# A change to a kernel

A Trainium2 kernel in raw Bass. Each change is traced through the code before it is run; then its result is given, and at the end why.

## The inputs

From the reference program:

~~~python
kernel_name = 'mk_lm_tower_d1_tok_ids512_r4_daef56'
~~~

The reference program's inputs, by name, type and shape:

~~~text
x: int32 [16, 256]
fside_BS_position: float32 [16, 256]
L0_tok_embeddings: float32 [3072, 128]
L0_tok_centers: float32 [3072]
L0_tok_log_variances: float32 [3072]
L0_attn_W_DQ: float32 [128, 64]
L0_attn_W_UQ: float32 [64, 256]
L0_attn_W_QR: float32 [64, 256]
L0_attn_W_DKV: float32 [128, 128]
L0_attn_W_UK: float32 [128, 64]
L0_attn_W_UV: float32 [128, 128]
L0_attn_W_KR: float32 [128, 64]
L0_attn_W_VR: float32 [128, 512]
L0_attn_W_O: float32 [512, 128]
L0_attn_q_ln_w: float32 [64]
L0_attn_kv_ln_w: float32 [128]
L0_attn_q_head_norm_w: float32 [64]
L0_attn_k_head_norm_w: float32 [64]
L0_ffn_w1: float32 [64, 128, 256]
L0_ffn_b1: float32 [64, 256]
L0_ffn_w2: float32 [64, 256, 128]
L0_ffn_b2: float32 [64, 128]
L0_ffn_router_w: float32 [128, 64]
L0_ffn_router_b: float32 [64]
~~~

## The kernel

This version passes the check below. Parts that the changes do not touch are left out, as marked.

~~~python
from contextlib import ExitStack
from dataclasses import dataclass
import numpy as np
import concourse.bass as bass
from concourse import mybir
F32 = mybir.dt.float32
F32R = mybir.dt.float32r
I32 = mybir.dt.int32
ACT = mybir.ActivationFunctionType
ALU = mybir.AluOpType
AX = mybir.AxisListType
P = 128
BATCH, SEQ, DIM = 16, 256, 128
TOKENS = BATCH * SEQ
# ... lines 15 to 19 left out
HEADS, KV, HD, DN, DR = 8, 2, 64, 32, 32
GROUP = HEADS // KV
LQ, LKV = 64, 128
EXPERTS, HIDDEN, ACTIVE = 64, 256, 42
# ... lines 24 to 28 left out
GT = 512
GROUPS = 4
SWEEP_TOKENS = GROUPS * GT
SWEEPS = TOKENS // SWEEP_TOKENS
WRING = 4
SPLIT_EARLY = 2
PARTS = 2
BLOCKS = 24
# ... lines 37 to 47 left out
LOW_AT, MIDDLE_AT, HIGH_AT = 34816, 53760, 135680
def after(eng, sem, value):
    if not isinstance(value, int) or value > 0:
        eng.wait_ge(sem, value)
def hold(eng, sem, value):
    eng.wait_ge(sem, value)
    if not isinstance(value, int):
        eng.nop(nofuse=True)
def chain(eng, sem, done):
    count = [done]
    def mark(instruction):
        instruction.then_inc(sem, 1)
        count[0] = count[0] + 1
    def settle():
        hold(eng, sem, count[0])
# ... lines 63 to 66 left out
def chained(eng, sem, done):
    return chain(eng, sem, done)[2]
def repeat(eng, step, n, body=2):
    for t in range(body):
        step(t, t)
    with eng.Fori(1, n // body) as i:
        for b in range(body):
            step(i * body + b, b)
# ... lines 75 to 81 stand in the diff
    with ExitStack() as whole:
        scattered = whole.enter_context(nc.semaphore("scattered"))
        rows_back = [whole.enter_context(nc.semaphore(f"rows_back{q}")) for q in range(TILES // QUAD)]
        def keep(name, shape, dt=F32):
            return whole.enter_context(nc.sbuf_tensor(name, shape, dt))
        h = keep("h", [P, TILES, DIM])
        ident = keep("ident", [P, P])
        ones_row = keep("ones_row", [1, P])
        mv = keep("mv", [P, TILES, 2])
        rstd = keep("rstd", [P, TILES])
        ones = keep("ones", [P, P])
        with ExitStack() as attention:
            def part(name, shape, dt=F32):
                return attention.enter_context(nc.sbuf_tensor(name, shape, dt))
# ... lines 96 to 117 left out
            with ExitStack() as tower:
                flag = tower.enter_context(nc.sbuf_tensor("flag", [1, 1], I32))
                e = embed_buffers(nc, tower)
                npos = tower.enter_context(nc.sbuf_tensor("npos", [P, TILES], F32))
# ... lines 122 to 128 left out
            with ExitStack() as mid:
# ... lines 130 to 136 left out
                neg_max = mid.enter_context(nc.sbuf_tensor("neg_max", [P, 4, HEADS], F32))
                rowsum = mid.enter_context(nc.sbuf_tensor("rowsum", [P, 4, HEADS], F32))
                rinv = mid.enter_context(nc.sbuf_tensor("rinv", [P, 4, HEADS], F32))
                rms_ready = mid.enter_context(nc.semaphore("rms_ready"))
                res_added = mid.enter_context(nc.semaphore("res_added"))
                tile_copied = mid.enter_context(nc.semaphore("tile_copied"))
                low = Place(nc, LOW_AT)
# ... lines 144 to 159 stand in the diff
                router, qk_normed, y_ready, mv_copied = attend(
# ... lines 161 to 167 stand in the diff
    def load(to, source):
        sp.dma_start(to, source).then_inc(loaded, 16)
        issued.append(to)
    issued = []
    half = DR // 2
    load(w["latent"][:, C_Q:C_KV], w_dq)
    load(w["latent"][:, C_KV:C_KR], w_dkv)
# ... lines 175 to 180 left out
    for g in range(KV):
# ... lines 182 to 184 left out
        rows = slice(g * HD, (g + 1) * HD)
# ... lines 186 to 193 left out
        at = slice(c * half, (c + 1) * half)
# ... lines 195 to 197 left out
def embed_buffers(nc, ctx):
    def sb(name, shape):
        return ctx.enter_context(nc.sbuf_tensor(name, shape, F32))
# ... lines 201 to 205 left out
def embed_by_block(nc, tok, pos, centers, logvar, emb, e, ident, ones, ones_row, causal, npos, wsum, rsum, source, flag,
# ... lines 207 to 210 left out
    with ExitStack() as ctx:
        def sb(name, shape, dt=F32):
            return ctx.enter_context(nc.sbuf_tensor("b_" + name, shape, dt))
        def sem(name):
            handle = ctx.enter_context(nc.semaphore("b_" + name))
            numbers.append(handle.num)
            return handle
# ... lines 218 to 241 left out
        slot = sb("slot", [P, TILES])
# ... lines 243 to 258 left out
        ps_b = ctx.enter_context(nc.psum_tensor("b_ps_b", [P, 512], F32))
# ... lines 260 to 293 left out
        def load_flag(eng, name):
            eng.wait_ge(flag_ready, 1)
            flag_of[name] = eng.value_load(flag[0:1, 0:1], min_val=0, max_val=P)
        block = ctx.enter_context(nc.Block(name="by_block"))
# ... lines 298 to 301 left out
        def _(sp):
# ... lines 303 to 309 left out
            sp.dma_start(by_slot[0:SPILL, :].rearrange("(s p) d -> p s d", p=P),
                         zeros[:].unsqueeze(1).broadcast_to([P, SLOT_TILES, P])).then_inc(cleared, 16)
# ... lines 312 to 328 left out
        def _(pool):
            pool.memset(ident[:], 0.0).then_inc(consts, 1)
# ... lines 331 to 357 left out
        def _(act):
            act.wait_ge(blocks_in, 32)
            act.activation(block_exp[:], blocks[:, 1, :], ACT.Exp, scale=-1.0).then_inc(block_expd, 1)
            def squares(q):
# ... lines 362 to 364 left out
                for k in range(QUAD):
                    t = q * QUAD + k
                    last = act.activation(square[:, q % 2, k, :], of_tile(q, k)[:, 0:P], ACT.Square,
                                          bias=npos[:, t:t + 1])
# ... lines 369 to 378 left out
            for i in range(LOADS):
# ... lines 380 to 382 left out
                act.activation(gauss_t[:, i % 2], ps_g[:, i % 2, :], ACT.Copy).then_inc(copied, 1)
            load_flag(act, "act")
        @block.vector
        def _(dve):
# ... lines 387 to 398 left out
            dve.scalar_tensor_tensor(out=abs_rows[:], in0=tok_f[:], scalar=CHR_JUMP, in1=pos_rows[:],
                                     op0=ALU.mult, op1=ALU.add).then_inc(abs_ready, 1)
# ... lines 401 to 414 left out
            dve.tensor_reduce(counts[:], own[:], AX.X, ALU.add).then_inc(counted, 1)
# ... lines 416 to 435 left out
            for q in range(QUADS):
                b, tiles = q % 2, range(QUAD)
# ... lines 438 to 469 left out
            low, high, weakest = (over_tiles(ps_b[:, edges_at][:, k * BLOCKS:(k + 1) * BLOCKS]) for k in range(3))
# ... lines 471 to 546 left out
def embed_general(nc, e, h, ident, npos, wsum_out, rsum_out, source, mixed_rows, stored, flag_of, spent):
    RING = 4
    PC = CHUNKS // PARTS
    cent, neg_prec, table = (e[k] for k in ("cent", "neg_prec", "table"))
    with ExitStack() as ctx:
        def sb(name, shape, dt=F32):
            return ctx.enter_context(nc.sbuf_tensor("g_" + name, shape, dt))
        def sem(name):
            return ctx.enter_context(nc.semaphore("g_" + name))
# ... lines 556 to 562 left out
        ps_t = [ctx.enter_context(nc.psum_tensor(f"g_ps_t{k}", [P, PC, P], F32)) for k in range(PARTS)]
        ps_h = ctx.enter_context(nc.psum_tensor("g_ps_h", [P, 2, 512], F32))
# ... lines 565 to 577 left out
        block = ctx.enter_context(nc.Block(name="g_embed"))
# ... lines 579 to 584 left out
        def _(act):
# ... lines 586 to 598 left out
            def step(t, r):
                copy_out(t - 3, 0)
                square(t, r)
                copy_out(t - 3, 1)
                exponential(t - 1, (r - 1) % RING)
# ... lines 604 to 613 left out
        def _(pool):
            def step(t, r):
                pool.wait_ge(squared, t + 1)
                pool.tensor_tensor(z[:, r, :], z[:, r, :], neg_prec[:], ALU.mult).then_inc(z_ready, 1)
# ... lines 618 to 624 left out
        def _(dve):
# ... lines 626 to 637 left out
            def step(t, r):
                if in_range(t, TILES):
                    select(t, r)
                done, ro = t - 3, (r - 3) % RING
                if in_range(done, TILES):
                    link = chained(dve, fin_step, done)
                    link(dve.reciprocal(rsum[:, ro:ro + 1], wsum[:, ro:ro + 1]))
                    dve.wait_ge(product, (done + 1) * PARTS)
                    dve.tensor_scalar(h[:, done, :], ps_h[:, ro % 2, 0:DIM], rsum[:, ro:ro + 1], None, ALU.mult
                                      ).then_inc(tile_done, 1)
                if not isinstance(t, int) or t >= 3:
                    hold(dve, tile_done, t - 2)
# ... lines 650 to 659 left out
        def _(pe):
# ... lines 661 to 677 left out
            def step(t, r):
                for k in range(PARTS):
                    turn(t, r, k)
                    multiply(t - 1, (r - 1) % 2, k)
# ... lines 682 to 685 left out
def front(nc, block, signals, h, ident, ones, w, w_loaded, wsum, rsum, source, mixed_rows, stored, rows_back, qk, v_all,
          rms, rms_ready, res_added, tile_copied):
    QUADS = TILES // QUAD
    ORDER = (0, 2, 1, 3)
    SLOTS_OF = 3
# ... lines 691 to 698 left out
    with ExitStack() as ctx:
        def sb(name, shape, dt=F32):
            return ctx.enter_context(nc.sbuf_tensor("p_" + name, shape, dt))
        def sem(name):
            return signals.enter_context(nc.semaphore("p_" + name))
# ... lines 704 to 709 left out
        rstd = sb("rstd", [P, 2, QUAD])
# ... lines 711 to 800 left out
        def _(act):
# ... lines 802 to 829 left out
            def copy_tile(n):
                if in_range(n, TILES):
# ... lines 832 to 841 left out
                    act.activation(v_all[:, t, :], ps_rkv[:, b, RES_COLS:RES_COLS + KV_COLS][:, V_AT], ACT.Copy,
                                   scale=rms_of).then_inc(tile_copied, 1)
# ... lines 844 to 958 left out
        def _(pe):
# ... lines 960 to 994 left out
            def pair(n):
                if in_range(n, TILES):
# ... lines 997 to 1001 left out
                    for m in range(2):
                        k = ORDER[(n + m) % QUAD]
                        rows = slice(m * LQ, (m + 1) * LQ)
                        pe.matmul(ps_q[:, (n + m) % SLOTS_OF, :], cq_t[rows, b, k % 2 * P:(k % 2 + 1) * P],
                                  w["q"][rows].rearrange("k j g d -> k (j g d)"), start=True, stop=True)
                    for m in range(2):
                        k, slot = ORDER[(n + m) % QUAD], (n + m) % SLOTS_OF
# ... lines 1009 to 1029 left out
def attend(nc, block, signals, h, ident, causal, w_out, k_scale, qk, v_all, rms, rms_ready, res_added, tile_copied, qkn, v_s, q_t,
# ... lines 1031 to 1033 left out
    with ExitStack() as ctx:
        def sb(name, shape, dt=F32):
            return ctx.enter_context(nc.sbuf_tensor(name, shape, dt))
        def sem(name):
            return signals.enter_context(nc.semaphore(name))
# ... lines 1039 to 1049 left out
        router = make_router(banks_s[0:2], banks_s[2:4], banks_p)
# ... lines 1051 to 1067 left out
        y_added = sem("y_added")
# ... lines 1069 to 1083 left out
        def _(act):
# ... lines 1085 to 1094 left out
            def exps(u, r, heads_of):
                if in_range(u, UNITS):
# ... lines 1097 to 1099 left out
                    for n in heads_of:
                        last = act.activation(sm[:, r, n, 0:keys], sm[:, r, n, 0:keys], ACT.Exp,
                                              bias=neg_max[:, r, n:n + 1], accum_out=rowsum[:, r, n:n + 1])
                    if HEADS - 1 in heads_of:
                        last.then_inc(exp_done, 1)
            def copy_mv(u):
                if in_range(u, UNITS):
                    act.wait_ge(mv_ready, u + 4)
                    act.activation(mv[:, bass.ds(u, 4), :], mv_ring[:], ACT.Copy).then_inc(mv_copied, 1)
            def step(u, r):
                if r == 1:
                    copy_mv(u - 9)
                if isinstance(u, int) and u == UNITS + 3:
                    router.first_exps(act, 0)
                copy_p(u - 4, r, 0)
                copy_k(u + 1, (r + 1) % 4)
                exps(u - 2, (r - 2) % 4, range(FIRST_EXPS, HEADS))
                if isinstance(u, int) and u == UNITS + 3:
                    router.copy_x(act, 1)
                if r % 2:
                    copy_p(u - 4, r, 1)
                exps(u - 1, (r - 1) % 4, range(0, FIRST_EXPS))
                if isinstance(u, int) and u == 0:
                    last_head_roots(act)
                if isinstance(u, int) and u == UNITS + 1:
                    router.root(act, 0)
                    router.norm(act, 0)
                    router.warm_exp(act)
                if isinstance(u, int) and u == UNITS + 2:
                    router.copy_x(act, 0)
                    router.norm(act, 1)
                if isinstance(u, int) and u == UNITS + 3:
                    router.second_exps(act, 0)
                    router.norm(act, 2)
# ... lines 1134 to 1143 left out
        def _(pool):
# ... lines 1145 to 1162 left out
            def step(u, r):
                norm_qk(u + 2, (r + 2) % 4)
                copy_v(u - 3, (r - 3) % 4)
                norm_p(u - 3, (r - 3) % 4)
# ... lines 1167 to 1171 left out
        def _(dve):
# ... lines 1173 to 1180 left out
            def add_y(u):
                if in_range(u, UNITS):
                    dve.wait_ge(y_ready, u + 1)
                    dve.tensor_tensor(h[:, u, :], h[:, u, :], ps_qy[:, 0, :], ALU.add).then_inc(y_added, 1)
# ... lines 1185 to 1206 left out
            def statistics(u, slot):
                if in_range(u, UNITS):
# ... lines 1209 to 1215 left out
                    dve.bn_aggr(mv_ring[:, slot, :], stats[:]).then_inc(mv_ready, 1)
            def step(u, r):
                copy_o(u - 5)
                if isinstance(u, int) and u == UNITS + 3:
                    router.maximum(dve, 0)
                    router.probabilities(dve, 0)
                    router.choose(dve, 0)
                    router.maximum(dve, 1)
                if isinstance(u, int) and u == UNITS + 4:
                    router.probabilities(dve, 1)
                    router.choose(dve, 1)
                copy_q(u, r)
                maximum(u - 1, (r - 1) % 4)
                copy_far(u, r)
                mask(u, r)
                invert(u - 2, (r - 2) % 4)
                add_y(u - 5)
                statistics(u - 5, (r - 5) % 4)
                if isinstance(u, int) and u == 0:
                    last_head_sums(dve)
                if isinstance(u, int) and u == 1:
                    last_head_rms(dve)
                if isinstance(u, int) and u == UNITS + 1:
                    dve.wait_ge(mv_copied, UNITS // 4 - 1)
                    router.shifted_of(dve, 0)
                    router.deviations(dve, 0)
            all_steps(dve, step)
        @block.tensor
        def _(pe):
# ... lines 1245 to 1301 left out
            def step(u, r):
                v = u - 4
                if isinstance(u, int) and u == UNITS + 4:
                    router.turn_x(pe, 2)
                turn_p(v, r, 0)
                if isinstance(u, int) and u == UNITS + 3:
                    router.turn_x(pe, 1)
                turn_k(u + 1, (r + 1) % 4)
                score(u, r)
                if r % 2:
                    turn_p(v, r, 1)
                project_out(u - 5)
                if isinstance(u, int) and u == UNITS + 2:
                    pe.wait_ge(masked, UNITS)
                    router.turn_x(pe, 0)
                if isinstance(u, int) and u == UNITS + 3:
                    router.logit(pe, 1)
                mix(v, r)
                if isinstance(u, int) and u == UNITS + 2:
                    router.logit(pe, 0)
                turn_q(u + 1, (r + 1) % 4)
# ... lines 1323 to 1328 left out
class Place:
    def __init__(self, nc, at):
        self.nc, self.at = nc, at
# ... lines 1332 to 1336 left out
        self.at = self.at + (size + 31) // 32 * 32
        return handle
@dataclass
class Routing:
# ... lines 1341 to 1356 left out
    turn_x: object
    logit: object
    turn_b1: object
    turn_comb: object
    hi_ready: object
    x_used: object
    exp_one: object
# ... lines 1364 to 1370 stand in the diff
    PART_TILES = (slice(0, TILES - QT), slice(TILES - QT, TILES))
    def sem(name):
        return signals.enter_context(nc.semaphore(name))
    rw = sb("rw", [P, EXPERTS])
    rb = sb("rb", [1, EXPERTS])
    shifted = sb("r_shifted", [P, TILES])
    root_of = sb("r_root", [P, TILES])
# ... lines 1378 to 1390 left out
    low = sb("low", [P, QT, 8])
# ... lines 1392 to 1402 left out
    hi_ready = sem("hi_ready")
# ... lines 1404 to 1414 left out
    comb_copied = sem("comb_copied")
    b1_turned = sem("b1_turned")
    b1_copied = sem("b1_copied")
# ... lines 1418 to 1421 left out
    def load_router(sp):
        sp.dma_start(rw[:], router_rev).then_inc(loads, 16)
        sp.dma_start(rb[:], router_b_rev.rearrange("(a n) -> a n", a=1)).then_inc(loads, 16)
# ... lines 1425 to 1427 left out
    def norm(act, q):
        if in_range(q, QUADS):
            act.wait_ge(ln_ready, 2 if q == QUADS - 1 else 1)
            after(act, turned, q - 1)
            for k in range(QT):
                t = q * QT + k
                last = act.activation(xn[:, q % 2, k, :], h[:, t, :], ACT.Identity, scale=rstd[:, t:t + 1],
                                      bias=shift[:, t:t + 1])
# ... lines 1436 to 1438 left out
    def copy_x(act, q):
        if in_range(q, QUADS):
# ... lines 1441 to 1443 left out
            act.activation(x_s[:, b], ps_x[b], ACT.Copy).then_inc(x_copied, 1)
            act.activation(x_hi[:, cols(q)], ps_x[b], ACT.Copy).then_inc(hi_ready, 1)
    def first_exps(act, q):
        if in_range(q, QUADS):
            b = q % 2
            act.wait_ge(max_ready, q + 1)
            for k in range(QT):
                last = act.activation(e1[:, b, k, :], ps_l[b][:, k * EXPERTS:(k + 1) * EXPERTS], ACT.Exp,
                                      bias=neg_max[:, b, k:k + 1], accum_out=s1[:, b, k:k + 1])
            last.then_inc(exp_one, 1)
    def second_exps(act, q):
        if in_range(q, QUADS):
            b = q % 2
            act.wait_ge(p_ready, q + 1)
            for k in range(QT):
                last = act.activation(e2[:, b, k, :], neg_p[:, b, k, :], ACT.Exp, scale=-1.0,
                                      bias=neg_r1[:, b, k:k + 1])
            last.then_inc(exp_two, 1)
    def weigh(act, q):
        if in_range(q, QUADS):
            b = q % 2
            act.wait_ge(r2_ready, q + 1)
            after(act, comb_turned, q - 1)
            for k in range(QT):
                last = act.activation(comb[:, b, k, :], top[:, b, k, :], ACT.Copy, scale=r2[:, b, k:k + 1])
            last.then_inc(comb_ready, 1)
    def copy_comb(act, q):
        if in_range(q, QUADS):
            act.wait_ge(comb_turned, q + 1)
            act.activation(comb_t[:, cols(q)], ps_c[q % 2][0:EXPERTS], ACT.Copy).then_inc(comb_copied, 1)
    def low_x(pool, q):
        pool.wait_ge(hi_ready, q + 1)
        pool.tensor_tensor(x_lo[:, cols(q)], x_s[:, q % 2], x_hi[:, cols(q)].bitcast(F32), ALU.subtract
                           ).then_inc(x_used, 1)
    def shifted_of(dve, part):
        at = PART_TILES[part]
        dve.tensor_scalar(shifted[:, at], mv[:, at, 1], LN_EPS, None, ALU.add).then_inc(var_eps, 1)
    def deviations(dve, part):
        at = PART_TILES[part]
        dve.wait_ge(rooted, part + 1)
        dve.reciprocal(rstd[:, at], root_of[:, at]).then_inc(ln_step, 1)
# ... lines 1485 to 1493 left out
    def probabilities(dve, q):
        if in_range(q, QUADS):
            b = q % 2
            dve.wait_ge(exp_one, q + 1)
            dve.scalar_tensor_tensor(out=neg_s1[:], in0=s1[:, b], scalar=-2.0, in1=s1[:, b], op0=ALU.mult,
                                     op1=ALU.add).then_inc(p_step, 1)
# ... lines 1500 to 1503 left out
    def choose(dve, q):
# ... lines 1505 to 1508 left out
        before = q * (2 * len(rounds) + 2)
# ... lines 1510 to 1525 left out
        dve.wait_ge(exp_two, q + 1)
        dve.scalar_tensor_tensor(out=top[:, b], in0=left[:], scalar=MARK, in1=e2[:, b], op0=ALU.is_gt,
                                 op1=ALU.mult).then_inc(top_step, 1)
        dve.wait_ge(top_step, before + 2 * len(rounds) + 1)
        dve.tensor_reduce(s2[:], top[:, b], AX.X, ALU.add).then_inc(top_step, 1)
        dve.wait_ge(top_step, before + 2 * len(rounds) + 2)
# ... lines 1532 to 1538 stand in the diff
            pe.wait_ge(normed, q + 1)
            after(pe, hi_ready, q - 1)
            for k in range(QT):
                last = pe.transpose(ps_x[q % 2][:, k * P:(k + 1) * P], xn[:, q % 2, k, :], ident[:])
            last.then_inc(turned, 1)
    def logit(pe, q):
        if in_range(q, QUADS):
            b = q % 2
            pe.wait_ge(loads, 32)
            after(pe, exp_one, q - 1)
            pe.matmul(ps_l[b][:, 0:QT * EXPERTS], ones_row[:],
                      rb[:].unsqueeze(1).broadcast_to([1, QT, EXPERTS]), start=True, stop=False)
            pe.wait_ge(x_copied, q + 1)
            for k in range(QT):
                last = pe.matmul(ps_l[b][:, k * EXPERTS:(k + 1) * EXPERTS], x_s[:, b, k * P:(k + 1) * P], rw[:],
                                 start=False, stop=(k == QT - 1))
# ... lines 1555 to 1563 stand in the diff
            after(pe, comb_copied, q - 1)
            pe.wait_ge(comb_ready, q + 1)
            for k in range(QT):
                last = pe.transpose(ps_c[q % 2][0:EXPERTS, k * P:(k + 1) * P], comb[:, q % 2, k, :], ident[:])
            last.then_inc(comb_turned, 1)
    return Routing(load_router, root, norm, warm_exp, copy_x, first_exps, second_exps, weigh, copy_comb, low_x,
                   shifted_of, deviations, maximum, probabilities, choose, copy_b1, turn_x, logit, turn_b1, turn_comb,
                   hi_ready, x_used, exp_one, b1_copied, comb_copied)
def route(block, router, qk_normed, y_ready, mv_copied, comb_t, comb_rows, f, loader):
    QUADS = TOKENS // GT
    @block.sync
    def _(sp):
        def write_rows(q):
            at = slice(q * GT, (q + 1) * GT)
            sp.wait_ge(router.comb_copied, q + 1)
            sp.dma_start(comb_rows[:, at], comb_t[:, at]).then_inc(f["rows_out"], 16)
# ... lines 1580 to 1587 left out
        sp.wait_ge(f["rows_out"], 16 * GROUPS)
# ... lines 1589 to 1593 left out
    def _(act):
        for s in range(1, QUADS):
# ... lines 1596 to 1600 left out
            router.copy_comb(act, s - 2)
            router.second_exps(act, s + 1)
            if s == 2:
                router.root(act, 1)
        router.copy_comb(act, QUADS - 2)
    @block.gpsimd
    def _(pool):
# ... lines 1608 to 1614 stand in the diff
        router.copy_b1(dve)
        router.probabilities(dve, 2)
        for q in range(2, QUADS):
            router.maximum(dve, q + 1)
            router.choose(dve, q)
            router.probabilities(dve, q + 1)
# ... lines 1621 to 1626 left out
    def _(pe):
        router.turn_b1(pe)
        for s in range(QUADS):
# ... lines 1630 to 1632 left out
            if s == 2:
                pe.wait_ge(router.b1_copied, 1)
            router.turn_comb(pe, s - 1)
def expert_buffers(nc, ctx, low, high):
    def sem(name):
        return ctx.enter_context(nc.semaphore(name))
    return {
        "w_raw": low("w_raw", [P, WRING, 2, HIDDEN]),
        "w_hi": low("w_hi", [P, WRING, 2, HIDDEN], F32R),
        "w_lo": high("w_lo", [P, WRING, 2, HIDDEN], F32R),
        "c_row": high("c_row", [P, WRING, SWEEP_TOKENS]),
        "b1_rows": low("b1_rows", [EXPERTS, HIDDEN]),
        "b2_rows": low("b2_rows", [EXPERTS, DIM]),
        "b1_in": sem("b1_in"),
        "b2_in": sem("b2_in"),
        "w_in": [sem(f"w_in{k}") for k in range(WRING)],
        "row_in": [sem(f"row_in{k}") for k in range(WRING)],
        "rows_out": sem("rows_out"),
        "hi_copied": sem("hi_copied"),
# ... lines 1652 to 1662 stand in the diff
        sp.dma_start(w_raw[:, r, 1, :].rearrange("p (c n) -> p c n", n=DIM),
                     self.w2[e].rearrange("(c p) n -> p c n", p=P)).then_inc(w_in, 16)
# ... lines 1665 to 1718 stand in the diff
                    sp.wait_ge(y_added, w * GROUPS + g + 1)
                    tiles = slice(g * GTILES, (g + 1) * GTILES)
                    sp.dma_start(y_tokens[w, :, tiles, :], h[:, w * GROUPS * GTILES:(w + 1) * GROUPS * GTILES, :]
                                 [:, tiles, :]).then_inc(stored, 16)
            with sp.Fori(1, ROUNDS) as i:
                for r in range(WRING):
                    load(0, i * WRING + r, r)
            sp.wait_ge(f["rows_out"], 16 * (TOKENS // GT))
            for w in range(1, SWEEPS):
                with sp.Fori(0, ROUNDS) as i:
                    for r in range(WRING):
                        load(w, i * WRING + r, r)
                store(w - 1)
            store(SWEEPS - 1)
# ... lines 1733 to 1819 stand in the diff
        def _(pe):
            def tokens(w, g):
                return slice(w * SWEEP_TOKENS + g * GT, w * SWEEP_TOKENS + (g + 1) * GT)
            def first(S, e, w, r, reuse):
                g, k = r % GROUPS, r // GROUPS
                if g == 0:
                    pe.wait_ge(w_split, e + 1)
                if reuse:
                    pe.wait_ge(gelu_done, S - 1)
                for c in range(HC):
                    at = slice(c * P, (c + 1) * P)
                    to = ps_h[:, r % 2, c, :]
                    pe.matmul(to, w_hi[:, k, 0, at], x_hi[:, tokens(w, g)], start=True, stop=False)
# ... lines 1833 to 1888 stand in the diff
    from concourse.bass_utils import run_bass_kernel_spmd as _run
    half = DR // 2
    inv_freq = 1.0 / 500000.0 ** (np.arange(0, DR, 2, dtype=np.float32) / DR)
    freqs = np.outer(np.arange(SEQ, dtype=np.float32), inv_freq)
    cos, sin = np.cos(freqs).astype(np.float32), np.sin(freqs).astype(np.float32)
    laid = {
# ... lines 1895 to 1897 left out
        "centers": inputs["L0_tok_centers"],
        "logvar": inputs["L0_tok_log_variances"],
    }
    for name in ("W_DQ", "W_UQ", "W_QR", "W_DKV", "W_UK", "W_UV", "W_KR", "W_VR", "W_O", "q_ln_w", "kv_ln_w",
                 "q_head_norm_w", "k_head_norm_w"):
        laid[name.lower()] = inputs["L0_attn_" + name]
# ... lines 1904 to 1910 stand in the diff
    laid["rope_sin"] = np.stack([-sin, sin])
    nc = _bacc.Bacc("TRN2", target_bir_lowering=False, num_devices=1)
    arrays, args = {}, []
    for name, value in laid.items():
        a = np.ascontiguousarray(value)
        arrays[f"in_{name}"] = a
# ... lines 1917 to 1921 left out
~~~

## The check

Each version is built for the chip and then run in the instruction-level simulator with its race detector on. The run must end, and the outputs must be finite and agree with the reference within bounds. A version can fail by a data race, a semaphore race, a deadlock, NaN or inf, wrong values, a read of memory that it has not written, or a refusal by the build. The simulator fills memory that was never written with NaN and refuses most reads of bytes that still belong to an earlier tile.

## Change 1, to the kernel above

~~~diff
--- before.py
+++ after.py
@@ -75,7 +75,7 @@
 def in_range(t, n):
     return not isinstance(t, int) or 0 <= t < n
 def lm_tower(nc, tok, pos, emb, centers, logvar, w_dq, w_uq, w_qr, w_dkv, w_uk, w_uv, w_kr, w_vr, w_o,
-             q_ln, kv_ln, q_hn, k_hn, w1, b1, w2, b2_rev, router_rev, router_b_rev, rope_cos, rope_sin, out):
+             q_ln, kv_ln, q_hn, k_hn, w1, b1, w2, b2, router_rev, router_b_rev, rope_cos, rope_sin, out):
     comb_rows = nc.dram_tensor("comb_rows", [EXPERTS, TOKENS], F32, kind="Internal").ap()
     by_slot = nc.dram_tensor("by_slot", [ROWS, P], F32, kind="Internal").ap()
     mixed_rows = nc.dram_tensor("mixed_rows", [SPILL, DIM], F32, kind="Internal").ap()
@@ -144,16 +144,17 @@
                 middle = Place(nc, MIDDLE_AT)
                 high = Place(nc, HIGH_AT)
                 f = expert_buffers(nc, mid, low, high)
-                b1_t = low("b1_t", [P, HIDDEN // P, EXPERTS])
+                b_t = low("b_t", [P, HIDDEN // P + 1, EXPERTS])
                 x_hi = middle("x_hi", [P, TOKENS], F32R)
                 x_lo = middle("x_lo", [P, TOKENS], F32R)
                 comb_t = middle("comb_t", [EXPERTS, TOKENS])
-                act_out = high("act_out", [P, 2, HIDDEN // P, GT])
-                scaled = high("scaled", [P, 4, HIDDEN // P, GT])
-                loader = ExpertLoads(f, comb_rows, w1, b1, w2, b2_rev)
+                gelu_out = high("gelu_out", [P, 4, HIDDEN // P, GT])
+                weighed = high("weighed", [P, 2, GT])
+                y_sum = high("y_sum", [P, SWEEPS, GROUPS, GT])
+                loader = ExpertLoads(f, comb_rows, w1, b1, w2, b2)
                 def make_router(ps_x, ps_l, ps_c):
                     return routing(nc, mid, Place(nc, middle.at), ps_x, ps_l, ps_c, h, ident, ones_row, router_rev,
-                                   router_b_rev, mv, rstd, x_hi, x_lo, comb_t, f, b1_t)
+                                   router_b_rev, mv, rstd, x_hi, x_lo, comb_t, f, b_t)
                 block = mid.enter_context(nc.Block(name="tower"))
                 last_heads = front(nc, block, mid, h, ident, ones, w, w_loaded, wsum, rsum, source, mixed_rows, stored,
                                    rows_back, qk, v_all, rms, rms_ready, res_added, tile_copied)
@@ -161,7 +162,7 @@
                     nc, block, mid, h, ident, causal, w["out"], w["k_scale"], qk, v_all, rms, rms_ready, res_added,
                     tile_copied, qkn, v_s, q_t, k_t, neg_max, rowsum, rinv, mv, make_router, *last_heads)
                 route(block, router, qk_normed, y_ready, mv_copied, comb_t, comb_rows, f, loader)
-                experts(nc, block, mid, middle, high, h, ident, x_hi, x_lo, comb_t, f, loader, b1_t, act_out, scaled,
+                experts(nc, block, mid, middle, high, h, ident, x_hi, x_lo, f, loader, b_t, gelu_out, weighed, y_sum,
                         router, out)
 def load_attention(sp, w, loaded, w_dq, w_uq, w_qr, w_dkv, w_uk, w_uv, w_kr, w_vr, w_o, q_ln, kv_ln, q_hn, k_hn,
                    rope_cos, rope_sin):
@@ -1364,7 +1365,7 @@
     b1_copied: object
     comb_copied: object
 def routing(nc, signals, sb, ps_x, ps_l, ps_c, h, ident, ones_row, router_rev, router_b_rev, mv, rstd, x_hi, x_lo,
-            comb_t, f, b1_t):
+            comb_t, f, b_t):
     QT = GT // P
     QUADS = TILES // QT
     HC = HIDDEN // P
@@ -1532,7 +1533,7 @@
         dve.reciprocal(r2[:, b], s2[:]).then_inc(r2_ready, 1)
     def copy_b1(dve):
         dve.wait_ge(b1_turned, 1)
-        dve.tensor_copy(b1_t[:], ps_c[1][:, 0:HC * EXPERTS].rearrange("p (c e) -> p c e", c=HC)
+        dve.tensor_copy(b_t[:], ps_c[1][:, 0:(HC + 1) * EXPERTS].rearrange("p (c e) -> p c e", c=HC + 1)
                         ).then_inc(b1_copied, 1)
     def turn_x(pe, q):
         if in_range(q, QUADS):
@@ -1555,9 +1556,11 @@
             last.then_inc(logits, 1)
     def turn_b1(pe):
         pe.wait_ge(f["b1_in"], 16)
+        pe.wait_ge(f["b2_in"], 16)
         for c in range(HC):
-            last = pe.transpose(ps_c[1][:, c * EXPERTS:(c + 1) * EXPERTS], f["b1_rows"][:, c * P:(c + 1) * P],
-                                ident[0:EXPERTS, 0:EXPERTS])
+            pe.transpose(ps_c[1][:, c * EXPERTS:(c + 1) * EXPERTS], f["b1_rows"][:, c * P:(c + 1) * P],
+                         ident[0:EXPERTS, 0:EXPERTS])
+        last = pe.transpose(ps_c[1][:, HC * EXPERTS:(HC + 1) * EXPERTS], f["b2_rows"][:], ident[0:EXPERTS, 0:EXPERTS])
         last.then_inc(b1_turned, 1)
     def turn_comb(pe, q):
         if in_range(q, QUADS):
@@ -1608,7 +1611,8 @@
         for q in range(QUADS):
             router.low_x(pool, q)
         for r in range(SPLIT_EARLY):
-            split_weights(pool, f, r, r, 32)
+            round_weights(pool, f, r, r, 32)
+            rest_of_weights(pool, f, r, r)
     @block.vector
     def _(dve):
         router.maximum(dve, 2)
@@ -1652,11 +1656,11 @@
         "w_split": sem("w_split"),
     }
 class ExpertLoads:
-    def __init__(self, f, comb_rows, w1, b1, w2, b2_rev):
-        self.f, self.comb_rows, self.w1, self.b1, self.w2, self.b2_rev = f, comb_rows, w1, b1, w2, b2_rev
+    def __init__(self, f, comb_rows, w1, b1, w2, b2):
+        self.f, self.comb_rows, self.w1, self.b1, self.w2, self.b2 = f, comb_rows, w1, b1, w2, b2
     def biases(self, sp):
         sp.dma_start(self.f["b1_rows"][:], self.b1).then_inc(self.f["b1_in"], 16)
-        sp.dma_start(self.f["b2_rows"][:], self.b2_rev).then_inc(self.f["b2_in"], 16)
+        sp.dma_start(self.f["b2_rows"][:], self.b2).then_inc(self.f["b2_in"], 16)
     def weights(self, sp, e, r):
         w_raw, w_in = self.f["w_raw"], self.f["w_in"][r]
         sp.dma_start(w_raw[:, r, 0, :], self.w1[e]).then_inc(w_in, 16)
@@ -1665,54 +1669,62 @@
     def row(self, sp, w, e, r):
         row = self.comb_rows[bass.ds(EXPERTS - 1 - e, 1), bass.ds(w * SWEEP_TOKENS, SWEEP_TOKENS)]
         sp.dma_start(self.f["c_row"][:, r, :], row.broadcast_to([P, SWEEP_TOKENS])).then_inc(self.f["row_in"][r], 16)
-def split_weights(pool, f, e, r, loaded, free=None):
+def round_weights(pool, f, e, r, loaded):
+    pool.wait_ge(f["w_in"][r], loaded)
+    pool.tensor_copy(f["w_hi"][:, r], f["w_raw"][:, r]).then_inc(f["hi_copied"], 1)
+def rest_of_weights(pool, f, e, r):
     w_raw, w_hi, w_lo = f["w_raw"], f["w_hi"], f["w_lo"]
-    pool.wait_ge(f["w_in"][r], loaded)
-    if free is not None:
-        free()
-    pool.tensor_copy(w_hi[:, r], w_raw[:, r]).then_inc(f["hi_copied"], 1)
     pool.wait_ge(f["hi_copied"], e + 1)
     pool.tensor_tensor(w_lo[:, r], w_raw[:, r], w_hi[:, r].bitcast(F32), ALU.subtract).then_inc(f["w_split"], 1)
-def experts(nc, block, signals, middle, high, h, ident, x_hi, x_lo, comb_t, f, loader, b1_t, act_out, scaled, router,
+def experts(nc, block, signals, middle, high, h, ident, x_hi, x_lo, f, loader, b_t, gelu_out, weighed, y_sum, router,
             out):
     LAG = 4
     RING = LAG
+    GELUS = 4
+    YS = 2
     STEPS = GROUPS * EXPERTS
     BODY = GROUPS * WRING
     ROUNDS = EXPERTS // WRING
+    BODIES = STEPS // BODY
+    ADDS = STEPS - GROUPS
     HC = HIDDEN // P
     GTILES = GT // P
     with ExitStack() as ctx:
         def sem(name):
             return signals.enter_context(nc.semaphore(name))
-        w_hi, w_lo, c_row, b2_rows, b2_in, row_in, w_split = (
-            f[k] for k in ("w_hi", "w_lo", "c_row", "b2_rows", "b2_in", "row_in", "w_split"))
-        s_hi = middle("s_hi", [P, RING, HC, GT], F32R)
-        s_lo = middle("s_lo", [P, RING, HC, GT], F32R)
-        y_t = high("y_t", [P, GROUPS, GT])
+        w_hi, w_lo, c_row, row_in, w_split = (f[k] for k in ("w_hi", "w_lo", "c_row", "row_in", "w_split"))
+        g_hi = middle("g_hi", [P, RING, HC, GT], F32R)
+        g_lo = middle("g_lo", [P, RING, HC, GT], F32R)
         warm = high("f_warm", [P, 1])
         ps_h = ctx.enter_context(nc.psum_tensor("f_ps_h", [P, 2, HC, GT], F32))
-        ps_y = ctx.enter_context(nc.psum_tensor("f_ps_y", [P, GROUPS, GT], F32))
+        ps_y = ctx.enter_context(nc.psum_tensor("f_ps_y", [P, YS, GT], F32))
+        ps_t = ctx.enter_context(nc.psum_tensor("f_ps_t", [P, 2, GT], F32))
         hidden = sem("hidden")
         gelu_done = sem("gelu_done")
-        scaled_ready = sem("scaled_ready")
-        hi_ready = sem("s_hi_ready")
-        lo_ready = sem("s_lo_ready")
+        hi_ready = sem("g_hi_ready")
+        lo_ready = sem("g_lo_ready")
         summed = sem("summed")
-        y_copied = sem("y_copied")
+        weigh_done = sem("weigh_done")
+        added = sem("added")
         y_turned = sem("y_turned")
         y_added = sem("f_y_added")
         stored = sem("stored")
         QUADS_OF_ROUTE = TOKENS // GT
         LAST = QUADS_OF_ROUTE - 1
-        FIRST_OF_COMB = 2
         y_tokens = out.rearrange("b s d -> (b s) d").rearrange("(w t p) d -> w p t d", w=SWEEPS, p=P)
+        def bodies(eng, w, step):
+            with eng.Fori(1, BODIES if w < SWEEPS - 1 else BODIES - 1) as i:
+                for r in range(BODY):
+                    step(i, r)
+            if w == SWEEPS - 1:
+                for r in range(BODY):
+                    step(BODIES - 1, r)
         @block.sync
         def _(sp):
             def load(w, e, r):
                 hold(sp, w_split, w * EXPERTS + e - (WRING - 1))
                 loader.weights(sp, e, r)
-                hold(sp, scaled_ready, (w * EXPERTS + e) * GROUPS - (WRING - 1) * GROUPS)
+                hold(sp, weigh_done, (w * EXPERTS + e) * GROUPS - (WRING - 1) * GROUPS)
                 loader.row(sp, w, e, r)
             def store(w):
                 for g in range(GROUPS):
@@ -1733,87 +1745,111 @@
             sp.wait_ge(stored, 16 * SWEEPS * GROUPS)
         @block.gpsimd
         def _(pool):
-            def split(e, r, loaded):
-                def free():
-                    hold(pool, summed, e * GROUPS - (WRING - 1) * GROUPS)
-                split_weights(pool, f, e, r, loaded, free)
-            for r in range(SPLIT_EARLY, WRING):
-                split_weights(pool, f, r, r, 32)
-            with pool.Fori(1, SWEEPS * ROUNDS) as i:
-                for r in range(WRING):
-                    split(i * WRING + r, r, i * 32 + 32)
+            def add(w, s, r):
+                g = r % GROUPS
+                pool.wait_ge(weigh_done, w * STEPS + s + 1)
+                if not isinstance(s, int) or s >= 2 * GROUPS:
+                    pool.wait_ge(added, w * ADDS + s - 2 * GROUPS + 1)
+                pool.tensor_tensor(y_sum[:, w, g, :], y_sum[:, w, g, :], weighed[:, r % 2, :], ALU.add
+                                   ).then_inc(added, 1)
+            def rest(E, r):
+                if in_range(E, SWEEPS * EXPERTS):
+                    rest_of_weights(pool, f, E, r)
+            def step(w, i, r):
+                if r % GROUPS == 2:
+                    rest(w * EXPERTS + i * WRING + r // GROUPS + 3, (r // GROUPS + 3) % WRING)
+                add(w, i * BODY + r, r)
+            rest(SPLIT_EARLY, SPLIT_EARLY)
+            for w in range(SWEEPS):
+                for r in range(BODY):
+                    if r >= GROUPS:
+                        step(w, 0, r)
+                    elif r == 2:
+                        rest(w * EXPERTS + 3, 3)
+                bodies(pool, w, lambda i, r: step(w, i, r))
         @block.scalar
         def _(act):
             def gelu(S, e, r):
+                if not isinstance(S, int) or S >= GELUS:
+                    act.wait_ge(lo_ready, S - (GELUS - 1))
                 hold(act, hidden, S + 1)
                 for c in range(HC):
-                    last = act.activation(act_out[:, r % 2, c, :], ps_h[:, r % 2, c, :], ACT.Gelu,
-                                          bias=b1_t[:, c, bass.ds(e, 1)])
+                    last = act.activation(gelu_out[:, r % GELUS, c, :], ps_h[:, r % 2, c, :], ACT.Gelu,
+                                          bias=b_t[:, c, bass.ds(e, 1)])
                 last.then_inc(gelu_done, 1)
-            def high(S, r, reuse):
-                act.wait_ge(scaled_ready, S + 1)
-                if reuse:
-                    act.wait_ge(summed, S - (LAG - 1))
-                act.activation(s_hi[:, r % RING], scaled[:, r % RING], ACT.Copy).then_inc(hi_ready, 1)
-            def copy_y(w, g):
-                act.wait_ge(summed, w * STEPS + (STEPS - GROUPS + g + 1))
-                act.activation(y_t[:, g, :], ps_y[:, g, :], ACT.Copy).then_inc(y_copied, 1)
+            def high(S, r):
+                if not isinstance(S, int) or S >= 0:
+                    act.wait_ge(gelu_done, S + 1)
+                    if not isinstance(S, int) or S >= RING:
+                        act.wait_ge(summed, S - (RING - 1))
+                    act.activation(g_hi[:, r % RING], gelu_out[:, r % GELUS], ACT.Copy).then_inc(hi_ready, 1)
+            def round_ahead(E, r, loaded):
+                if in_range(E, SWEEPS * EXPERTS):
+                    act.wait_ge(f["w_in"][r], loaded)
+                    if not isinstance(E, int) or E >= WRING:
+                        act.wait_ge(summed, (E - (WRING - 1)) * GROUPS)
+                    act.activation(f["w_hi"][:, r], f["w_raw"][:, r], ACT.Copy).then_inc(f["hi_copied"], 1)
+            def step(w, i, r):
+                S, e = w * STEPS + i * BODY + r, i * WRING + r // GROUPS
+                gelu(S, e, r)
+                if w == 0 and isinstance(i, int) and i == 0 and r == 1:
+                    router.weigh(act, LAST)
+                if r % GROUPS == 1:
+                    ahead = r // GROUPS + SPLIT_EARLY
+                    round_ahead(w * EXPERTS + i * WRING + ahead, ahead % WRING,
+                                (w * ROUNDS + i + ahead // WRING) * 32 + 32)
+                high(S - 1, (r - 1) % BODY)
+                if w == 0 and isinstance(i, int) and i == 0 and r == 4:
+                    router.copy_comb(act, LAST)
             act.activation(warm[:], ident[:, 0:1], ACT.Gelu)
             act.wait_ge(router.b1_copied, 1)
             for w in range(SWEEPS):
-                start = w * STEPS
                 for r in range(BODY):
-                    if w and 1 <= r <= GROUPS:
-                        copy_y(w - 1, r - 1)
-                    gelu(start + r, r // GROUPS, r)
-                    if w == 0 and r == 1:
-                        router.weigh(act, LAST)
-                    if w or r:
-                        high(start + (r - 1), (r - 1) % BODY, w > 0 or r - 1 >= LAG)
-                    if w == 0 and r == 4:
-                        router.copy_comb(act, LAST)
-                with act.Fori(1, STEPS // BODY) as i:
-                    for r in range(BODY):
-                        gelu(start + i * BODY + r, i * WRING + r // GROUPS, r)
-                        high(start + i * BODY + (r - 1), (r - 1) % BODY, True)
-            high(SWEEPS * STEPS - 1, BODY - 1, True)
-            for g in range(GROUPS):
-                copy_y(SWEEPS - 1, g)
+                    step(w, 0, r)
+                bodies(act, w, lambda i, r: step(w, i, r))
+            high(SWEEPS * STEPS - 1, BODY - 1)
         @block.vector
         def _(dve):
-            def scale(S, rows_loaded, r, reuse):
-                g, k = r % GROUPS, r // GROUPS
+            def weigh(w, i, r):
+                s, g, k = i * BODY + r, r % GROUPS, r // GROUPS
+                S = w * STEPS + s
                 if g == 0:
-                    dve.wait_ge(row_in[k], rows_loaded)
-                if reuse:
-                    dve.wait_ge(lo_ready, S - (RING - 1))
-                dve.wait_ge(gelu_done, S + 1)
-                dve.tensor_tensor(scaled[:, r % RING], act_out[:, r % 2],
-                                  c_row[:, k, g * GT:(g + 1) * GT].unsqueeze(1).broadcast_to([P, HC, GT]), ALU.mult
-                                  ).then_inc(scaled_ready, 1)
+                    dve.wait_ge(row_in[k], (w * ROUNDS + i) * 16 + 16)
+                if isinstance(s, int) and s < GROUPS:
+                    to = y_sum[:, w, g, :]
+                else:
+                    to = weighed[:, r % 2, :]
+                    if not isinstance(s, int) or s >= GROUPS + 2:
+                        dve.wait_ge(added, w * ADDS + s - (GROUPS + 1))
+                    elif w:
+                        dve.wait_ge(added, w * ADDS)
+                dve.wait_ge(summed, S + 1)
+                dve.scalar_tensor_tensor(out=to, in0=ps_y[:, r % YS, :],
+                                         scalar=b_t[:, HC, bass.ds(i * WRING + k, 1)],
+                                         in1=c_row[:, k, g * GT:(g + 1) * GT], op0=ALU.add, op1=ALU.mult
+                                         ).then_inc(weigh_done, 1)
             def low(S, r):
-                dve.wait_ge(hi_ready, S + 1)
-                dve.tensor_tensor(s_lo[:, r % RING], scaled[:, r % RING], s_hi[:, r % RING].bitcast(F32), ALU.subtract
-                                  ).then_inc(lo_ready, 1)
+                if not isinstance(S, int) or 0 <= S < SWEEPS * STEPS:
+                    dve.wait_ge(hi_ready, S + 1)
+                    dve.tensor_tensor(g_lo[:, r % RING], gelu_out[:, r % GELUS], g_hi[:, r % RING].bitcast(F32),
+                                      ALU.subtract).then_inc(lo_ready, 1)
             def add_y(w, g):
                 dve.wait_ge(y_turned, w * GROUPS + (g + 1))
                 tiles = slice(w * (GROUPS * GTILES) + g * GTILES, w * (GROUPS * GTILES) + (g + 1) * GTILES)
-                dve.tensor_tensor(h[:, tiles, :], h[:, tiles, :], ps_y[:, g, :].rearrange("p (t d) -> p t d", d=DIM),
+                dve.tensor_tensor(h[:, tiles, :], h[:, tiles, :], ps_t[:, g % 2, :].rearrange("p (t d) -> p t d", d=DIM),
                                   ALU.add).then_inc(y_added, 1)
+            def step(w, i, r):
+                weigh(w, i, r)
+                low(w * STEPS + i * BODY + r + 2, (r + 2) % BODY)
+            dve.wait_ge(router.b1_copied, 1)
+            low(0, 0)
+            low(1, 1)
             for w in range(SWEEPS):
-                start = w * STEPS
-                rows = w * (16 * ROUNDS)
                 for r in range(BODY):
-                    if w and 2 <= r < 2 + GROUPS:
-                        add_y(w - 1, r - 2)
-                    scale(start + r, rows + 16, r, w > 0 or r >= RING)
-                    if w or r:
-                        low(start + (r - 1), (r - 1) % BODY)
-                with dve.Fori(1, STEPS // BODY) as i:
-                    for r in range(BODY):
-                        scale(start + i * BODY + r, rows + i * 16 + 16, r, True)
-                        low(start + i * BODY + (r - 1), (r - 1) % BODY)
-            low(SWEEPS * STEPS - 1, BODY - 1)
+                    step(w, 0, r)
+                    if w and r < GROUPS:
+                        add_y(w - 1, r)
+                bodies(dve, w, lambda i, r: step(w, i, r))
             for g in range(GROUPS):
                 add_y(SWEEPS - 1, g)
         @block.tensor
@@ -1833,56 +1869,49 @@
                     pe.matmul(to, w_hi[:, k, 0, at], x_lo[:, tokens(w, g)], start=False, stop=False)
                     last = pe.matmul(to, w_lo[:, k, 0, at], x_hi[:, tokens(w, g)], start=False, stop=True)
                 last.then_inc(hidden, 1)
-            def second(S, r, first_step, last_step):
-                g, k, slot = r % GROUPS, r // GROUPS, r % RING
+            def second(S, r, reuse):
+                k, slot, to = r // GROUPS, r % RING, ps_y[:, r % YS, :]
                 pe.wait_ge(lo_ready, S + 1)
+                if reuse:
+                    pe.wait_ge(weigh_done, S - (YS - 1))
                 for c in range(HC):
                     at = slice(c * P, (c + 1) * P)
-                    pe.matmul(ps_y[:, g, :], w_hi[:, k, 1, at], s_hi[:, slot, c, :], start=first_step and c == 0,
-                              stop=False)
-                    pe.matmul(ps_y[:, g, :], w_hi[:, k, 1, at], s_lo[:, slot, c, :], start=False, stop=False)
-                    last = pe.matmul(ps_y[:, g, :], w_lo[:, k, 1, at], s_hi[:, slot, c, :], start=False,
-                                     stop=last_step and c == HC - 1)
+                    pe.matmul(to, w_hi[:, k, 1, at], g_hi[:, slot, c, :], start=(c == 0), stop=False)
+                    pe.matmul(to, w_hi[:, k, 1, at], g_lo[:, slot, c, :], start=False, stop=False)
+                    last = pe.matmul(to, w_lo[:, k, 1, at], g_hi[:, slot, c, :], start=False, stop=(c == HC - 1))
                 last.then_inc(summed, 1)
-            def bias_y(w, g):
-                pe.matmul(ps_y[:, g, :], b2_rows[:], comb_t[:, tokens(w, g)], start=False, stop=False)
             def turn_y(w, g):
-                pe.wait_ge(y_copied, w * GROUPS + (g + 1))
+                n = w * GROUPS + g
+                if n < 2:
+                    pe.wait_ge(router.comb_copied, QUADS_OF_ROUTE)
+                else:
+                    pe.wait_ge(y_added, n - 1)
+                pe.wait_ge(added, (w + 1) * ADDS - (GROUPS - 1) + g)
                 for t in range(GTILES):
-                    last = pe.transpose(ps_y[:, g, t * P:(t + 1) * P], y_t[:, g, t * P:(t + 1) * P], ident[:])
+                    last = pe.transpose(ps_t[:, g % 2, t * P:(t + 1) * P], y_sum[:, w, g, t * P:(t + 1) * P], ident[:])
                 last.then_inc(y_turned, 1)
             pe.wait_ge(router.hi_ready, QUADS_OF_ROUTE)
             pe.wait_ge(router.x_used, QUADS_OF_ROUTE)
             pe.wait_ge(router.exp_one, QUADS_OF_ROUTE)
-            pe.wait_ge(b2_in, 16)
             for w in range(SWEEPS):
                 start = w * STEPS
                 for r in range(BODY):
-                    if LAG <= r < LAG + GROUPS:
-                        after(pe, y_added, (w - 1) * GROUPS + (r - LAG + 1))
-                    if w == 0 and r == LAG + FIRST_OF_COMB:
-                        pe.wait_ge(router.comb_copied, QUADS_OF_ROUTE)
-                    if r >= LAG:
-                        second(start + (r - LAG), r - LAG, r - LAG < GROUPS, False)
-                    elif w:
-                        second(start - LAG + r, BODY - LAG + r, False, True)
+                    if w or r >= LAG:
+                        second(start + r - LAG, (r - LAG) % BODY, w > 0 or r - LAG >= YS)
                     if w == 0 and r == LAG - 1:
                         router.turn_comb(pe, LAST)
                     first(start + r, w * EXPERTS + r // GROUPS, w, r, w > 0 or r >= 2)
-                    if w and 1 <= r <= GROUPS:
-                        turn_y(w - 1, r - 1)
-                    if r >= BODY - GROUPS:
-                        bias_y(w, r - (BODY - GROUPS))
-                with pe.Fori(1, STEPS // BODY) as i:
+                    if w and GROUPS - 1 <= r < 2 * GROUPS - 1:
+                        turn_y(w - 1, r - (GROUPS - 1))
+                with pe.Fori(1, BODIES) as i:
                     for r in range(BODY):
                         at = start + i * BODY
-                        second(at + (r - LAG), (r - LAG) % BODY, False, False)
+                        second(at + (r - LAG), (r - LAG) % BODY, True)
                         first(at + r, w * EXPERTS + i * WRING + r // GROUPS, w, r, True)
             for r in range(LAG):
-                second(SWEEPS * STEPS - LAG + r, BODY - LAG + r, False, True)
-                if r:
-                    turn_y(SWEEPS - 1, r - 1)
-            turn_y(SWEEPS - 1, GROUPS - 1)
+                second(SWEEPS * STEPS - LAG + r, BODY - LAG + r, True)
+            for g in range(GROUPS):
+                turn_y(SWEEPS - 1, g)
 _OUTS = [((BATCH, SEQ, DIM), "float32")]
 def kernel(**inputs):
     import concourse.bacc as _bacc
@@ -1904,7 +1933,7 @@
     laid["w1"] = inputs["L0_ffn_w1"]
     laid["b1"] = inputs["L0_ffn_b1"]
     laid["w2"] = inputs["L0_ffn_w2"]
-    laid["b2_rev"] = np.asarray(inputs["L0_ffn_b2"])[::-1]
+    laid["b2"] = inputs["L0_ffn_b2"]
     laid["router_rev"] = np.asarray(inputs["L0_ffn_router_w"])[:, ::-1]
     laid["router_b_rev"] = np.asarray(inputs["L0_ffn_router_b"])[::-1]
     laid["rope_cos"] = cos
~~~

### Trace

1. Hunks in order.
- `b2_rev` becomes `b2`, and its DMA source is unreversed.
- `b1_t` [P,2,64] becomes `b_t` [P,3,64] in `low`.
- `act_out`, `scaled` and `y_t` go; `gelu_out`, `weighed` and `y_sum` come in `high`.
- `turn_b1` and `copy_b1` add a third transpose, of `b2_rows`, into `ps_c[1]`.
- - `split_weights` divides into `round_weights` and `rest_of_weights`, which share `hi_copied`.
- `ps_y` shrinks to 2 banks; `ps_t` takes 2.
- Pool adds into `y_sum` under the new `added`; ACT rounds most weights; DVE weighs after the second matmul under `weigh_done`; PE reads `g_hi` and `g_lo`.

2. Constants. SWEEPS = 4096/2048 = 2, STEPS = 256, BODY = 16, ROUNDS = 16, BODIES = 16, ADDS = 252, HC = 2.

3. Space, low. From 34816: `w_raw` 8192, `w_hi` 8192, `b1_rows` 1024, `b2_rows` 512, `b_t` 768 end at 53504, below 53760. Middle: 53760 + 3·16384 = 102912, plus `g_hi` and `g_lo` at 16384 each, ends at 135680 = `HIGH_AT`.

4. Space, high. From 135680: `w_lo` 8192, `c_row` 32768, `gelu_out` 16384, `weighed` 4096, `y_sum` 16384, `f_warm` 32 end at 213536. The earlier end was 209440. The Trainium skill's SBUF page gives 224 KiB active, about 208 KiB (212992) after the descriptor scratch. The new end is 544 bytes above 212992 but far below 229376. The skill does not say at which end the scratch lies, and the body of `Place` (1332 to 1336) is left out. `LOW_AT` = 34816 leaves 16512 bytes over the 18304 of the printed `keep` buffers, which would suit a scratch at the bottom, but would equally suit unseen attention buffers. This stays an open risk for the build.

5. PSUM. `ps_h` takes 4 banks, `ps_y` 2, `ps_t` 2: eight. The old code waited `comb_copied` only before its third `ps_y` bank, so the last two banks were those of `ps_c`. `ps_t` now stands there, and `turn_y` for n < 2 has `pe.wait_ge(router.comb_copied, QUADS_OF_ROUTE)`. Later turns wait `y_added` n-1, which frees bank n-2.

6. Bias. `b2_rows` [64,128] turns into [128,64] at columns 128 to 191 of `ps_c[1]`, after the moved wait `f["b2_in"], 16`. `copy_b1` reads 192 columns. `b_t[:, HC, ds(i*WRING+k, 1)]` is b2[e], one value per model column, which matches the transposed `ps_y`. `c_row` takes row 63-e of the reversed comb. Hence (y + b2)·c is the right value. One PSUM input, one SBUF input and a [P,1] scalar are legal on VectorE.

7. `weighed`. For s = 6, slot 0 was used by s = 4, whose add is number 1. `wait added, s - 5` gives 1, right. For s = 255 in sweep 1, 252 + 250 = 502, which is the add of s = 253. At the start of sweep 1, s = 4 waits 252. In Pool, s = 8 waits `added` 1, the add of s = 4 into the same group; s = 4 to 7 rely on `weigh_done`, which covers the DVE's seeding of `y_sum`. The final `turn_y` with g = 3 waits 504, all adds; g = 0 waits 501, which is s = 252. These close.

8. Rings. `gelu` with S = 4 waits `lo_ready` 1, the last reader of slot 0, and `high(0)` precedes that through `hi_ready`. `ps_h` reuse waits `gelu_done`. `high(4)` waits `summed` 1, freeing `g_hi[0]`; `low(4)` waits `hi_ready` 5, which implies it. `second(2)` waits `weigh_done` 1 before it reuses bank 0 of `ps_y`.

9. Router overlay. `Place(nc, middle.at)` shares bytes with `g_hi`. `high(0)` no longer follows a DVE multiply; does it overtake the router's `choose`? On ACT, `router.weigh(act, LAST)` at r = 1 waits `r2_ready` for the last quad and stands before `high(0)`. `high(3)` follows `hidden` 4, which follows `turn_comb(LAST)`, as before. No new hole is seen there.

10. Weights for reuse. `round_ahead(4)` waits `summed` 4, so every PE reader of expert 0 has finished. `rest(4)` waits `hi_copied` 5, behind that. For sweep 1, E = 66 and 67 come from r = 1 and 5; E = 64 and 65 from the last body of sweep 0. The Pool's `rest(67, 3)` at r = 2 fills the gap. Loaded counts agree: E = 4 needs 64 on `w_in[0]`.

11. Deadlock. Pool reaches `rest(E)` before `add(4E-10)` and waits for ACT step 4E-7. That step needs `hidden` 4E-6; PE `first(4E-7)` stands behind `second(4E-11)`, which needs weigh 4E-13, which needs the add of 4E-15. Pool has already passed that add. No cycle.

12. `hi_copied` has two producers now. Pool, in `route`: round(0), wait 1, rest(0), round(1), wait 2, rest(1). ACT, at i = 0, r = 1: `round_ahead(2, 2, 32)` ends with `.then_inc(f["hi_copied"], 1)`. Is ACT's increment ordered after the Pool's second? ACT reaches it after `gelu(1)`, hence `hidden` ≥ 2. Steps 0 and 1 are both expert 0, and `first` waits only `w_split, e + 1` = 1 at g = 0. That is `rest(0)`, issued before `round(1)`. PE's `x_used` wait concerns `low_x`, earlier still. `router.weigh` waits `r2_ready`, a DVE chain that does not run through the Pool's weight work. `w_in[2]` ≥ 32 is a load.

13. E = 2 takes neither of the two remaining guards: `E >= WRING` is false, so there is no `summed` wait, and nothing reads `hi_copied` on ACT. So the Pool's `pool.wait_ge(f["hi_copied"], 2)` can be met by round(0) plus ACT's round of expert 2, with the Pool's round(1) unfinished.

14. Does Pool order rescue it? The skill says consecutive Pool instructions are no barrier between the cores, and the code itself waits for completion here. If ACT's increment arrives first, `rest(1)` reads `w_hi[:, 1]` while it is being written. In ordinary timing ACT's increment is later, since six matmuls per step and two gelus lie between, so the values would likely come out right. The order is still only one of time. Before the change, every `hi_copied` increment came from Pool, which waited for each before the next.

15. For E ≥ 2 all remaining increments are ACT's, in order, and Pool has passed 2, so only the wait for 2 is open. `w_split` stays with Pool alone, `added` with Pool, `weigh_done` and `lo_ready` with DVE.

16. Forecast. The concrete fault is the wait for `hi_copied` 2, which an increment from Pool or one from ACT can meet: a semaphore race, whatever the values. The build may refuse earlier if the high region's 213536 bytes exceed the usable end, which the printed lines cannot settle. The race is the better supported failure.

Verdict before the run: it fails with a semaphore race (chance of passing: 17 in 100).

### Result

The version failed with a semaphore race.

~~~text
SemaphoreRace: Activation (I-6431) increments semaphore 184:hi_copied from 2 to 3 and is not ordered after Pool (I-5296)'s wait for it >= 2, which can be met by Pool (I-5294) (incremented it to 2) and also by this update: on hardware the wait may pass after either.
~~~

## Trying a fix

Step 12 found this fault: the update from 2 to 3 is ACT's `round_ahead(2, 2, 32)`, and the open Pool wait for 2 is that of `rest_of_weights` for expert 1. ACT must wait for `w_split` 2, which Pool raises only after that wait.

~~~diff
--- before.py
+++ after.py
@@ -1789,4 +1789,6 @@
                     if not isinstance(E, int) or E >= WRING:
                         act.wait_ge(summed, (E - (WRING - 1)) * GROUPS)
+                    else:
+                        act.wait_ge(w_split, SPLIT_EARLY)
                     act.activation(f["w_hi"][:, r], f["w_raw"][:, r], ACT.Copy).then_inc(f["hi_copied"], 1)
             def step(w, i, r):
~~~

Experts 2 and 3 now round behind `w_split` 2, so every ACT increment of `hi_copied` follows both Pool increments and both Pool waits. Later ones follow ACT's own order. Pool's first two splits precede its expert loop and need nothing from these ACT steps, so no cycle appears. Space and counts stay. The remaining risk is a second fault hidden so far, in the overlaid buffers or the sweep boundary. Chance of passing: 82 in 100.

The patched version passed the check.

The run confirms that the order through `w_split` 2 removes the race and that no other fault shows, though the patched version was not run on a chip. It cures the fault. It gives up overlap: Activation's round of expert 2, and the work queued behind it, waits for Pool's split of expert 1. Expert 3 repeats a wait already met. A wait at the same place for `hi_copied` 2 would ask for less, since Activation's increment would then follow the counted ones; no run tested it.

## Why change 1 failed

The rule is that an increment which a wait did not count, and by which the wait can also be met in place of one that it counted, must be ordered after that wait or after the increments that it counted. Before the change Pool alone incremented `hi_copied` and waited after each increment.

Whether a chip would give wrong values is not shown. The GPSIMD page of the Trainium skill reports stale reads where a Pool instruction reads partitions that a different core wrote. Here both instructions cover the same 128 partitions, so each core reads its own share.

The trace in hindsight. The forecast was right. Steps 12 and 13 decided it and hold: of Pool's weight work, `hidden` 2 rests only on `w_split` 1, and expert 2 has no `summed` guard. The message's transition fits step 14's timing, which was a guess: "ACT's increment is later".

Step 14 goes too far elsewhere. The missing barrier that it cites is between different cores, and here each core reads only partitions that it wrote itself, so "reads `w_hi[:, 1]` while it is being written" does not follow from it.

The result settles step 4's open doubt, since the build accepted the space; that step rested on the left-out body of `Place`. Step 9 leaned on the unprinted router layout. The patched version keeps that order and passed, so the simulator accepts it.

To carry over. When a change moves part of one engine's work to another engine but keeps the shared counting semaphore, check for each wait whether an increment of the new engine that the wait does not count could arrive before those it counts. Trace whether the new engine's own waits put that increment after the wait itself or after the counted increments; a wait on an earlier increment of the same producer, as `w_split` 1 is here, does neither.
